# A change to a kernel

A Trainium2 kernel in raw Bass. Each change is traced through the code before it is run; then its result is given, and at the end why.

## The inputs

From the reference program:

~~~python
kernel_name = 'mk_flamingo_gated_d2_seqx_r4_5016f5'
~~~

The reference program's inputs, by name, type and shape:

~~~text
x: float32 [8, 256, 512]
ctx_2048: float32 [8, 256, 512]
g_xattn: float32 [2]
g_ffn: float32 [2]
L0_xattn_Wh: float32 [4, 128, 128]
L0_xattn_wg_w: float32 [512, 512]
L0_xattn_wo_w: float32 [512, 512]
L0_xattn_gn_gamma: float32 [512]
L0_xattn_gn_beta: float32 [512]
L0_ffn_W_up: float32 [512, 512]
L0_ffn_W_down: float32 [512, 512]
L0_ffn_W_gate: float32 [8, 512]
L0_ffn_W_expert: float32 [512, 512]
L1_ffn_w_gate: float32 [512, 64]
L1_ffn_w_shared_up: float32 [512, 256]
L1_ffn_w_shared_down: float32 [128, 512]
L1_ffn_w_up: float32 [64, 512, 128]
L1_ffn_w_down: float32 [64, 64, 512]
~~~

## The kernel

This version passes the check below. Parts that the changes do not touch are left out, as marked.

~~~python
from contextlib import ExitStack
import numpy as np
import concourse.bass as bass
from concourse import mybir
F32 = mybir.dt.float32
BF16 = mybir.dt.bfloat16
U32 = mybir.dt.uint32
ALU = mybir.AluOpType
ACT = mybir.ActivationFunctionType
AX = mybir.AxisListType
P = 128
NB, S, D = 8, 256, 512
T = S // P
NT = NB * T
KC = D // P
# ... lines 16 to 18 left out
G = 4
NG = HS // G
E0 = 8
E1, HE, TOPK, CAP = 64, 64, 6, 256
# ... lines 23 to 42 left out
def build(nc, io, out):
# ... lines 44 to 50 left out
    with ExitStack() as outer:
        def sem(name):
            return outer.enter_context(nc.semaphore(name))
        def sb(name, shape, dt=F32, ctx=outer):
            return ctx.enter_context(nc.sbuf_tensor(name, shape, dt))
# ... lines 56 to 66 left out
        with ExitStack() as mid:
            wg = sb("wg", [P, KC, D], ctx=mid)
            wo = sb("wo", [P, KC, D], ctx=mid)
# ... lines 70 to 119 left out
def pair_weights(v):
    flat = [v[n][:, :, :].rearrange("p k d -> p (k d)") for n in ("wo", "wupT", "wdnT", "wmix", "wg")] + [v["wpair"][:, :]]
# ... lines 122 to 131 left out
def hold(eng, s, n, passed):
    eng.wait_ge(s, n)
    eng.sem_inc(passed, 1)
def setup_and_scores(nc, io, outer, mid, v):
# ... lines 136 to 139 left out
    sb = lambda n, s, d=F32: mid.enter_context(nc.sbuf_tensor(n, s, d))
# ... lines 141 to 172 left out
    def sync(sp):
# ... lines 174 to 206 left out
        weights("wo_in", "wo")
# ... lines 208 to 263 left out
    def vector(dve):
# ... lines 265 to 271 left out
        with dve.Fori(0, NB // 2) as i:
            for u in range(2):
# ... lines 274 to 289 left out
                dve.sem_inc(xn_ok, 1)
                dve.sem_inc(x_free, 1)
# ... lines 292 to 307 left out
    def tensor(pe):
        mm = nc.tensor.matmul
        pe.sem_inc(v_ok, 1)
        pe.sem_inc(xT_mm, 2)
        pe.wait_ge(whT_in, 16)
        for h in range(H0):
            last = mm(pX[:, h * P:(h + 1) * P], whT[:, h, :], whT[:, h, :], start=True, stop=True)
        last.then_inc(gram_mm, 1)
        pe.wait_ge(zero_set, 1)
        for k in range(3):
            mm(pS[k][:, :], zeros[:, 0:P], zeros[:, :], start=True, stop=False, skip_group_check=True)
# ... lines 319 to 326 left out
        def values(i, u):
# ... lines 328 to 331 left out
            for t in range(T):
                for h in range(H0):
                    last = mm(pY[:, t * D + h * P:t * D + (h + 1) * P], cT[u][:, h, t * P:(t + 1) * P], wh[:, h, :], start=True, stop=True)
            last.then_inc(v_mm, 1)
        def queries(i, u):
            pe.wait_ge(xT_ok, at(i, u))
            for h in range(H0):
                last = mm(pX[:, h * S:(h + 1) * S], gram[:, h, :], xnT[u][:, h, :], start=True, stop=True)
            last.then_inc(q_mm, 1)
        def scores(i, u):
            for h in range(H0):
                mm(pS[h // 2][:, (h % 2) * S:(h % 2 + 1) * S], cT[u][:, h, 0:P], qT[:, h, :], start=False, stop=False, skip_group_check=True)
                last = mm(pS[2][:, h * P:(h + 1) * P], cT[u][:, h, P:S], qT[:, h, P:S], start=False, stop=False, skip_group_check=True)
# ... lines 345 to 363 left out
        for k in range(3):
            last = mm(pS[k][:, :], zeros[:, 0:P], zeros[:, :], start=False, stop=True, skip_group_check=True)
# ... lines 366 to 368 left out
F.out0+0 T.S0+1 T.sum1a+2 T.sum1b+2 F.stats+0 T.V4+2 F.norm+0 T.V5+2 T.V6+2 T.Q7+2 F.out1+0 T.S1+1 T.sum1c+2 F.gateA+0 T.add0+2 F.turnA+0 F.turnB+0
R.x0+3 T.S2+1 T.V7+2 T.Z1+2 T.A1+2 R.acc+2 T.add1+2 T.cT+1 F.next+0 F.gateB+0 T.S3+1 T.P0+1 R.stats+2 F.x1a+0 R.keep+2 T.S4+1 T.M0+1 F.x1b+0 T.Q0+1
R.turnA+2 R.norm+2 F.stats2+0 R.turnB+2 F.norm2+0 T.Q1+1 T.V0+1 F.turn2A+0 F.turn2B+0 R.gates+2 T.S5+1 R.top+2 F.best+0 F.mix+0 R.x1+3 T.S6+1 F.upA+0
# ... lines 372 to 376 left out
F.out0/7 R.x0/4 T.S0/6 F.out1/7 T.sum1a/5 F.stats/7 T.add0/5 T.S1/6 F.norm/7 F.gateA/7 T.Q7/5 T.cT/6 T.sum1b/5 F.turnA/7 T.V4/5 T.sum1c/5 T.V5/5
T.S2/6 F.turnB/7 F.gateB/7 T.S3/6 T.P0/6 T.Z1/5 T.V6/5 R.x1/4 T.V7/5 T.S4/6 T.add1/5 T.A1/5 T.M0/6 R.stats/5 F.x1a/7 T.Q0/6 F.x1b/7 T.Q1/6 R.norm/5
F.stats2/7 T.V0/6 R.turnA/5 R.turnB/5 T.V1/6 F.norm2/7 T.S5/6 F.turn2A/7 F.turn2B/7 R.gates/5 T.S6/6 F.keys/7 F.mix/7 R.top/5 F.best/7 T.S7/6 T.P1/6
F.upA/7 T.Q2/6 F.weight/7 F.upB/7 F.expert0/7 T.Q3/6 T.M1/6 R.x2/4 R.weigh/5 F.expert1/7 T.sum0a/6 R.pos/5 T.V2/6 T.sum0b/6 T.Q4/6 R.keep/5 L.load/7 R.slots/5
F.down0/7 T.sum0c/6 T.Q5/6 F.down1/7 T.Q6/6 T.V3/6 T.Z0/6 T.Q7/6 F.stats3/7 R.x3/4 F.norm3/7 T.A0/6 L.V4/6 L.S0/7 L.S1a/7 L.V5/6 T.add0/6 R.x0/5
L.S1b/7 L.S2/7 L.V6/6 L.V7/6 T.cT/7 T.A1/6 L.up0a/7 T.add1/6 R.x1/5 L.S3a/7 L.S4/7 L.S3b/7 L.up0b/7 L.P0/7 R.x2/5 R.stats/6 L.S5/7 L.S6a/7 L.M0/7 L.up0c/7 L.up0d/7
R.norm/6 L.S7/7 L.S6b/7 R.turnA/6 R.turnB/6 R.x3/5 R.acc/5 R.acc/6 L.P1/7 L.Q0/7 R.gates/6 R.keep/6 L.Q1/7 L.V0/7 R.top/6 L.Q2/7 L.M1/7 R.pos/6 L.V1/7 L.Q3/7
R.slots/6 R.x0/6 R.weigh/6 L.V2/7 R.x1/6 R.x2/6 L.Q4/7 L.V3/7 L.A0/7 L.add0/7 L.stats0/7 R.x3/6 L.Q5/7 L.V4/7 L.norm0/7 L.Q6/7 L.V5/7 L.turn0/7 L.Q7/7 L.gates0/7 L.top0/7
# ... lines 385 to 389 left out
LB = NB - 1
LATE = (3, 4, 5, 6)
UPS = tuple(c for c in range(NB) if c not in LATE)
RELEASES = {
    "F.out0": ("n_ok", 2, 1), "F.out1": ("n_ok", 2, 2), "F.turnA": ("yT_ok", 2, 1), "F.turnB": ("yT_ok", 2, 2),
    "F.gateA": ("zT_ok", 2, 1), "F.gateB": ("zT_ok", 2, 2), "F.x1a": ("x1_ok", 2, 1), "F.x1b": ("x1_ok", 2, 2),
# ... lines 396 to 398 left out
    "T.M0": ("mrow_ok", 2, 1), "T.M1": ("mrow_ok", 2, 2), "T.Z0": ("sums_ok", 2, 1), "T.Z1": ("sums_ok", 2, 2),
# ... lines 400 to 402 left out
    "L.pos0": ("route_ok", 1, 1), "L.pos1": ("route_ok", 1, 2), "L.M0": ("mrow_ok", 2, 1), "L.S6b": ("mx_ok", 8, 11),
} | {f"L.up{c}": ("raw_ok", 0, c + 1) for c in range(len(UPS))}
RELEASES["L.up0a"] = RELEASES.pop("L.up0")
PIECES = {name: (i, n, slice(2 * half, 2 * half + 2) if halved else slice(0, G), halved) for i, (name, n, half, halved) in enumerate((
    ("L.S0", 0, 0, False), ("L.S1a", 1, 0, True), ("L.S1b", 1, 1, True), ("L.S2", 2, 0, False), ("L.S3a", 3, 0, True), ("L.S4", 4, 0, False),
    ("L.S3b", 3, 1, True), ("L.S5", 5, 0, False), ("L.S6a", 6, 0, True), ("L.S7", 7, 0, False), ("L.S6b", 6, 1, True)))}
CHOSEN = {("L.V4", 6): 2, ("L.up0a", 7): 3, ("L.M0", 7): 2, ("R.turnA", 6): 3, ("R.turnB", 6): 2}
QUADS = {f"{p}.{u}{n}": (s, n + 1) for u, s in (("S", "mx_ok"), ("Q", "exp_ok")) for n in range(8) for p in "TL" if p + u != "LS"}
def schedule():
    units = [(name, s - lag) for s in range(STEPS) for name, lag in ORDER if 0 <= s - lag < NB]
    units[units.index(("F.gateA", 0))] = ("G.gateA", 0)
    units[units.index(("F.gateB", 0))] = ("G.gateB", 0)
# ... lines 415 to 422 stand in the diff
SCHEDULE = schedule()
def occupants():
    placed, holder, last, kept, lent = {}, [None] * (NW + 1), -1, None, False
    free = lambda old, c: (RELEASES[old][0], RELEASES[old][1] * c + RELEASES[old][2])
    for name, b in SCHEDULE:
        if name == "L.S1a":
            placed[name, b] = [free(*old) for old in holder[0:2]]
            lent = True
# ... lines 431 to 450 left out
    held, lent, waits = ("n_ok", 4), None, {}
# ... lines 452 to 475 left out
def main_loop(nc, io, outer, mid, v):
    sem = lambda n: outer.enter_context(nc.semaphore(n))
    sb = lambda n, s, d=F32: mid.enter_context(nc.sbuf_tensor(n, s, d))
    ident, ident16, ones32, ones16, before16 = (v[n] for n in "ident ident16 ones32 ones16 before16".split())
    mhalf, iota_e, place_e, tg_x, tg_f, AT = (v[n] for n in "mhalf iota_e place_e tg_x tg_f AT".split())
    wg, wo, wupT, wdnT, wmix, wg1, wsu, wsd = (v[n] for n in "wg wo wupT wdnT wmix wg1 wsu wsd".split())
# ... lines 482 to 485 left out
    probs = [put(f"t_probs{k}", [P, G, D], 8 * k) for k in range(NP)]
# ... lines 487 to 489 left out
    psum0 = put("t_psum", [P, G, D], 56)
# ... lines 491 to 498 left out
    zT = put("f_zT", [P, KC, S], 105)
# ... lines 500 to 506 left out
    diag = [put(f"e_diag{u}", [P, TOPK // 2, P], 113 + 1.5 * u) for u in range(2)]
# ... lines 508 to 514 left out
    nmx = two("t_nmx", [P, KC, G])
    nmr = sb("t_nmr", [P, 2, KC, G])
    nmp = sb("t_nmp", [P, KC, G, HD], BF16)
# ... lines 518 to 532 left out
    xaddr = two("r_xaddr", [P, T, TOPK], U32)
    quad = banks[:, 0:G, :]
    pair_b = banks[:, G:G + 2, :]
    work = [banks[:, G + k, :] for k in range(NW + 1)]
    pV = banks[:, G + NW, :]
    def bank(name, b):
        return work[WORK[name, b][0]]
    def out_bank(t, b):
        return quad[:, t, :] if b == 1 else bank(f"F.out{t}", b)
    halves = lambda t: t[:, :].rearrange("p (k s) -> p k s", k=2)
    W = {}
    for name in (
            "o_mm", "nT_mm", "gate_mm", "x1_mm", "x2T_mm", "lg_mm", "up_mm", "ex_mm", "dn_mm",
            "s_mm", "mT_mm", "st_mm", "pv_mm", "z_mm",
            "x4T_mm", "gt_mm", "su_mm", "pos_mm",
            "f_chain", "t_chain", "r_chain",
            "f_var", "f_rstd_ok", "n_ok", "zT_ok", "x1_ok", "x2n_ok", "gap_ok", "mix_ok", "e_ok", "x2_ok", "q_ok",
            "mx_ok", "nmp_ok", "sum_ok", "sums_ok", "att_ok", "x3_ok",
            "r_var", "r_rstd_ok", "x4n_ok", "m_ok", "route_ok", "shT_ok",
            "yT_ok", "x2T_ok", "uT_ok", "egap_ok", "mrow_ok", "exp_ok", "kept_ok", "x4T_ok", "top_ok", "mark_ok", "etop_ok", "raw_ok", "es_ok",
            "zero_ok",
            "nr_kept", "nr_in", "x_in", "xnT_in", "val_in", "cT_in", "key_in0", "key_in1", "accst0", "accst1", "acc_in", "xscat0", "xscat1", "xs_zero", "y_zero"):
        W[name] = sem("b_" + name)
    last = lambda b, t: b + 1 + t
    def tiles(b, t):
        return (range(T), slice(0, T), b + 1) if t is None else ((t,), slice(t, t + 1), last(b, t))
    def load_front(sp, b):
        sp.wait_ge(stored[b % 2], 2 * 16 * (b // 2 + 1))
        if b:
            sp.wait_ge(W["o_mm"], 2 * b)
        sp.dma_start(val[:, :, :], v_d[b, :, :].rearrange("p (t d) -> p t d", t=T)).then_inc(W["val_in"], 16)
# ... lines 564 to 610 left out
    def gpsimd(pool):
        g_ = nc.gpsimd
        g_.memset(nmp[:, :, :, :], 0.0).then_inc(W["zero_ok"], 1)
        g_.memset(cum16[0][:, :], 0.0).then_inc(W["zero_ok"], 1)
        pool.wait_ge(at_done, 4)
        for u in range(2):
            g_.iota(tokk[u], pattern=[[TOPK * P, T], [1, TAG]], base=u * TOPK * S - NOWHERE, channel_multiplier=TOPK,
                    allow_small_or_imprecise_dtypes=True).then_inc(W["zero_ok"], 1)
            g_.iota(topf[u][:, :, TOPK:TAG], pattern=[[0, T], [1, TAG - TOPK]], base=E1, channel_multiplier=0,
                    allow_small_or_imprecise_dtypes=True).then_inc(W["zero_ok"], 1)
        def f_rsqrt(k):
            def stage(b):
                pool.wait_ge(W["f_var"], nth_norm(b, k))
                g_.tensor_tensor(rstdF[:, :], vepsF[:, :], mhalf[:, :], ALU.pow).then_inc(W["f_rstd_ok"], 1)
# ... lines 625 to 629 left out
            def stage(b):
                pool.wait_ge(W["r_var"], last(b, t))
                g_.tensor_tensor(rstdR[:, t:t + 1], vepsR[:, t:t + 1], mhalf[:, t:t + 1], ALU.pow).then_inc(W["r_rstd_ok"], 1)
            return stage
        def sum_up(g, n):
            s = KC * g + n
            def stage(b):
# ... lines 637 to 648 left out
                for q in range(G):
# ... lines 650 to 653 left out
            def stage(b):
                pool.wait_ge(W["att_ok"], 2 * b + g + 1)
                since(pool, W[f"accst{b % 2}"], 16 * (b // 2))
                g_.tensor_tensor(acc[b % 2][:, g, :], xs[b % 2][:, g, :], att[:, :], ALU.add).then_inc(W["x3_ok"], 1)
            return stage
        def send_row(b, t, k):
            g_.indirect_dma_start(out=xs_d, out_offset=bass.IndirectOffsetOnAxis(ap=xaddr[b % 2][:, t, k:k + 1], axis=0),
                                  in_=normR[b % 2][:, t, :], in_offset=None, bounds_check=E1 * CAP - 1,
                                  oob_is_err=False).then_inc(W[f"xscat{b % 2}"], 16)
        def send_rows(n):
            def stage(b):
                if n == 0:
                    pool.wait_ge(W["route_ok"], b + 1)
                    if b == 0:
                        pool.wait_ge(W["xs_zero"], 16 * PAIRS)
                per = T * TOPK // 4
                for j in range(n * per, (n + 1) * per):
                    send_row(b, j // TOPK, j % TOPK)
            return stage
        def last_rows(t, first, end):
            def stage(b):
                pool.wait_ge(W["route_ok"], last(b, t))
                for k in range(first, end):
                    send_row(b, t, k)
            return stage
        steps({"R.stats": r_rsqrt, "F.stats": f_rsqrt(1), "F.stats2": f_rsqrt(2), "F.stats3": f_rsqrt(3),
               "T.add0": add(0), "T.add1": add(1), "T.sum0a": sum_up(0, 1), "T.sum0b": sum_up(0, 2), "T.sum0c": sum_up(0, 3),
               "T.sum1a": sum_up(1, 1), "T.sum1b": sum_up(1, 2), "T.sum1c": sum_up(1, 3),
               "R.x0": send_rows(0), "R.x1": send_rows(1), "R.x2": send_rows(2), "R.x3": send_rows(3),
               "L.stats0": last_rsqrt(0), "L.stats1": last_rsqrt(1),
               "L.rows0a": last_rows(0, 0, 4), "L.rows0b": last_rows(0, 4, TOPK), "L.rows1": last_rows(1, 0, TOPK)})
    def scalar(act):
        A = nc.scalar.activation
        act.wait_ge(consts_ok, 5)
        def f_affine(half):
            def stage(b):
                if b == 0:
                    act.wait_ge(v["gate_in"], 16 * 3)
                act.wait_ge(W["nT_mm"], 2 * b + half + 1)
                p = halves(bank(f"F.turn{'AB'[half]}", b))
                for j in range(2):
                    k = 2 * half + j
                    done = A(hT[:, k, :], p[:, j, :], ACT.Identity, bias=beta[:, k:k + 1], scale=gamma[:, k:k + 1])
                done.then_inc(W["yT_ok"], 1)
            return stage
        def f_turn2(half):
            def stage(b):
                act.wait_ge(W["x2T_mm"], 2 * b + half + 1)
                A(normT[:, 2 * half:2 * half + 2, :], halves(bank(f"F.turn2{'AB'[half]}", b)), ACT.Copy).then_inc(W["x2T_ok"], 1)
            return stage
        def f_best(b):
            act.wait_ge(W["gap_ok"], b + 1)
            p = halves(bank("F.mix", b))
# ... lines 707 to 709 left out
        def f_up(half):
            def stage(b):
                act.wait_ge(W["up_mm"], 2 * b + half + 1)
                A(hT[:, 2 * half:2 * half + 2, :], halves(bank(f"F.up{'AB'[half]}", b)), ACT.Relu).then_inc(W["uT_ok"], 1)
            return stage
        def rows_of(g):
            def stage(b):
                act.wait_ge(W["mT_mm"], 2 * b + g + 1)
                A(mrow[g][:, :], bank(f"{'TL'[b == LB]}.M{g}", b)[:, :].bitcast(BF16)[:, 0:D], ACT.Copy).then_inc(W["mrow_ok"], 1)
# ... lines 719 to 721 left out
            def stage(b):
                e = 8 * b + s
                since(act, W["pv_mm"], e - NP + 1)
                before = 2 * b + g - 1
                since(act, W["sum_ok"], 3 * before + (1, 1, 2, 3)[n])
                act.wait_ge(W["st_mm"], e + 1)
                A(probs[s % NP][:, :, :], quad[:, :, :], ACT.Exp, scale=SCALE1).then_inc(W["exp_ok"], 1)
            return stage
        def last_exps(n):
            def stage(b):
                act.wait_ge(W["pv_mm"], 8 * b - NP + n + 1)
                act.wait_ge(W["st_mm"], 8 * b + n + 1)
                A(probs[n % NP][:, :, :], quad[:, :, :], ACT.Exp, scale=SCALE1).then_inc(W["exp_ok"], 1)
            return stage
        def keep(g):
            def stage(b):
                act.wait_ge(W["pv_mm"], 8 * b + 4 * g + 4)
                since(act, W["x3_ok"], 2 * b + g)
                A(att[:, :], pV[:, :], ACT.Copy).then_inc(W["kept_ok"], 1)
            return stage
        def r_turn(half):
            def stage(b):
                act.wait_ge(W["x4T_mm"], 2 * b + half + 1)
                since(act, W["nr_kept"], 16 * b)
                A(normRT[:, 2 * half:2 * half + 2, :], halves(bank(f"R.turn{'AB'[half]}", b)), ACT.Copy).then_inc(W["x4T_ok"], 1)
            return stage
        def r_exps(part):
            def stage(b):
                each, ts, n = tiles(b, part)
                act.wait_ge(W["top_ok"], n)
                A(etop[:, ts, :], top[:, ts, :], ACT.Exp, scale=-1.0).then_inc(W["etop_ok"], 1)
                act.wait_ge(W["etop_ok"], 2 * n - 1)
                A(etop[:, ts, :], etop[:, ts, :], ACT.Identity, bias=ones32[:, 0:1]).then_inc(W["etop_ok"], 1)
            return stage
        def last_turn(t):
            def stage(b):
                act.wait_ge(W["x4T_mm"], 2 * b + t + 1)
                act.wait_ge(W["nr_kept"], 16 * b)
                A(normRT[:, :, t * P:(t + 1) * P], bank(f"L.turn{t}", b)[:, :].rearrange("p (k s) -> p k s", k=KC), ACT.Copy).then_inc(W["x4T_ok"], 1)
# ... lines 761 to 765 left out
        fills = [(xs_d, p, "xs_zero") for p in range(PAIRS)] + [(y_d, p, "y_zero") for p in range(NB * S * TOPK // (P * HC))]
# ... lines 767 to 772 left out
        stages = {"F.turnA": f_affine(0), "F.turnB": f_affine(1), "F.turn2A": f_turn2(0), "F.turn2B": f_turn2(1), "F.best": f_best,
                  "F.upA": f_up(0), "F.upB": f_up(1), "T.M0": rows_of(0), "T.M1": rows_of(1), "T.V3": keep(0), "T.V7": keep(1),
                  "R.turnA": r_turn(0), "R.turnB": r_turn(1), "R.pos": r_exps(None),
                  "L.M0": rows_of(0), "L.M1": rows_of(1), "L.V3": keep(0), "L.V7": keep(1)}
# ... lines 777 to 784 left out
        for name in ["T.M0", "T.M1"] + [f"T.Q{s}" for s in range(NG * KC)]:
            stages[name] = clearing(stages[name], lambda b: b < 2)
        def shared_raw(c):
            def stage(b):
                act.wait_ge(W["su_mm"], c + 1)
                A(raw[c], bank(f"L.up{c}" if c else "L.up0a", b)[:, :], ACT.Copy).then_inc(W["raw_ok"], 1)
# ... lines 791 to 795 left out
    def vector(dve):
# ... lines 797 to 823 left out
        def f_gate(half):
            def stage(b):
                dve.wait_ge(W["yT_ok"], 2 * b + half + 1)
                dve.wait_ge(W["gate_mm"], 2 * b + half + 1)
                V.scalar_tensor_tensor(out=zT[:, 2 * half:2 * half + 2, :], in0=halves(quad[:, G - 1 - half, :] if b == 0 else bank(f"F.gate{'AB'[half]}", b)), scalar=0.0,
                                       in1=hT[:, 2 * half:2 * half + 2, :], op0=ALU.max, op1=ALU.mult).then_inc(W["zT_ok"], 1)
            return stage
        def f_res1(t):
            def stage(b):
                dve.wait_ge(W["x1_mm"], 2 * b + t + 1)
                if t == 0:
                    dve.wait_ge(W["x_in"], 16 * (b + 1))
                V.scalar_tensor_tensor(out=xs[b % 2][:, t, :], in0=bank(f"F.x1{'ab'[t]}", b)[:, :], scalar=tg_x[:, 0:1],
                                       in1=xin[:, t, :], op0=ALU.mult, op1=ALU.add).then_inc(W["x1_ok"], 1)
# ... lines 838 to 849 left out
        def f_best(b):
            dve.wait_ge(W["lg_mm"], b + 1)
            p = halves(bank("F.mix", b))
# ... lines 853 to 855 left out
        def f_weight(b):
            dve.wait_ge(W["egap_ok"], b + 1)
            x, p = xs[b % 2], halves(bank("F.mix", b))
# ... lines 859 to 864 left out
        def f_expert(t):
            def stage(b):
                x = xs[b % 2]
                dve.wait_ge(W["ex_mm"], 2 * b + t + 1)
                V.scalar_tensor_tensor(out=x[:, t, MIX:D], in0=bank(f"F.expert{t}", b)[:, 0:D - MIX], scalar=rw[:, t:t + 1],
                                       in1=x[:, t, MIX:D], op0=ALU.mult, op1=ALU.add).then_inc(W["e_ok"], 1)
            return stage
        def f_down(t):
            def stage(b):
                x = xs[b % 2]
                dve.wait_ge(W["dn_mm"], 2 * b + t + 1)
                dve.wait_ge(W["mix_ok"], 2 * b + t + 1)
                dve.wait_ge(W["e_ok"], 2 * b + t + 1)
                V.scalar_tensor_tensor(out=x[:, t, :], in0=bank(f"F.down{t}", b)[:, :], scalar=tg_f[:, 0:1], in1=x[:, t, :],
                                       op0=ALU.mult, op1=ALU.add).then_inc(W["x2_ok"], 1)
# ... lines 880 to 893 left out
            def stage(b):
                dve.wait_ge(W["s_mm"], 8 * b + n + 1)
                if m == 0:
                    since(dve, W["nmp_ok"], 2 * b + g - 1)
                V.tensor_reduce(nmx[g][:, m, :], quad[:, :, :], axis=AX.X, op=ALU.max, negate=True).then_inc(W["mx_ok"], 1)
# ... lines 899 to 902 left out
            def stage(b):
                dve.wait_ge(W["s_mm"], 8 * b + i + 1)
                V.tensor_reduce(nmx[g][:, m, qs], (pair_b if halved else quad)[:, :, :], axis=AX.X, op=ALU.max, negate=True).then_inc(W["mx_ok"], 1)
            return stage
        def parts(g):
            def stage(b):
                dve.wait_ge(W["mx_ok"], 8 * b + (KC * (g + 1) if b < LB else (7, 11)[g]))
                dve.wait_ge(W["zero_ok"], 1)
                since(dve, W["mT_mm"], 2 * b + g)
                link("t", V.tensor_copy(nmp[:, :, :, 0], nmx[g][:, :, :]))
                link("t", V.tensor_tensor(nmr[:, 0, :, :], nmx[g][:, :, :], nmp[:, :, :, 0], ALU.subtract))
                link("t", V.tensor_copy(nmp[:, :, :, 1], nmr[:, 0, :, :]))
                link("t", V.tensor_tensor(nmr[:, 1, :, :], nmr[:, 0, :, :], nmp[:, :, :, 1], ALU.subtract))
                V.tensor_copy(nmp[:, :, :, 2], nmr[:, 1, :, :]).then_inc(W["nmp_ok"], 1)
            return stage
        def attended(g):
            def stage(b):
# ... lines 920 to 924 left out
                z = bank(f"T.Z{g}" if by_pool else f"L.V{KC * g}", b)
# ... lines 926 to 936 left out
            def stage(b):
                dve.wait_ge(W["att_ok"], 2 * b + g + 1)
                dve.wait_ge(W[f"accst{b % 2}"], 16 * (b // 2))
                V.tensor_tensor(acc[b % 2][:, g, :], xs[b % 2][:, g, :], att[:, :], ALU.add).then_inc(W["x3_ok"], 1)
# ... lines 941 to 948 left out
            def stage(b):
                dve.wait_ge(W["x3_ok"], 2 * b + t + 1)
                link("r", V.bn_stats(stR[:, t, :], acc[b % 2][:, t, :]))
                link("r", V.bn_aggr(mvR[:, t, :], stR[:, t, :]))
                V.tensor_scalar(vepsR[:, t:t + 1], mvR[:, t, 1:2], LN_EPS, None, ALU.add).then_inc(W["r_var"], 1)
            return stage
        def next_tokens(b):
            V.tensor_scalar(tokk[b % 2], tokk[b % 2], float(2 * TOPK * S), None, ALU.add)
        def last_norm(t):
            def stage(b):
                dve.wait_ge(W["r_rstd_ok"], last(b, t))
                if t == 0:
                    dve.wait_ge(W[f"xscat{b % 2}"], 16 * T * TOPK * (b // 2))
                    dve.wait_ge(W["x4T_mm"], 2 * b)
                V.tensor_scalar(normR[b % 2][:, t, 0:D], acc[b % 2][:, t, :], mvR[:, t, 0:1], rstdR[:, t:t + 1],
                                ALU.subtract, ALU.mult).then_inc(W["x4n_ok"], 1)
                if t == 0:
                    next_tokens(b)
            return stage
        def r_norm(b):
            dve.wait_ge(W["r_rstd_ok"], b + 1)
            since(dve, W[f"xscat{b % 2}"], 16 * T * TOPK * (b // 2))
# ... lines 971 to 976 left out
        def r_top(part):
            def stage(b):
                each, ts, n = tiles(b, part)
                if b == 0:
                    dve.wait_ge(W["zero_ok"], 6)
                dve.wait_ge(W["gt_mm"], n)
                gates = lambda t: bank("R.gates", b) if part is None else bank(f"L.gates{t}", b)
# ... lines 984 to 994 left out
                for t in each:
                    ins = V.tensor_copy(topf[b % 2][:, t, 0:TOPK], found(t)[:, 0:TOPK].bitcast(U32))
# ... lines 997 to 1013 left out
        def r_slots(part):
            def stage(b):
# ... lines 1016 to 1019 left out
                held = bank("R.pos" if part is None else f"L.pos{part}", b)
# ... lines 1021 to 1027 left out
                if part != 1:
                    since(dve, W[f"xscat{u}"], 16 * T * TOPK * (b // 2))
                V.tensor_scalar(xaddr[u][:, ts, :], slot8[:, :, 0:TOPK], -1.0, float(ROWS_END), ALU.mult, ALU.add).then_inc(W["route_ok"], 1)
            return stage
        def r_weigh(part):
            def stage(b):
                each, ts, n = tiles(b, part)
                dve.wait_ge(W["etop_ok"], 2 * n)
                link("r", V.reciprocal(sig[:, ts, :], etop[:, ts, :]))
                link("r", V.tensor_reduce(wsum[:, 0, ts], sig[:, ts, 0:TOPK], axis=AX.X, op=ALU.add))
                link("r", V.reciprocal(wsum[:, 1, ts], wsum[:, 0, ts]))
                for t in each:
                    V.tensor_scalar(comb_all[:, b * T + t, :], sig[:, t, 0:TOPK], wsum[:, 1, t:t + 1], tg_f[:, 1:2], ALU.mult, ALU.mult)
            return stage
        stages = {"G.gateA": f_gate(0), "G.gateB": f_gate(1), "F.stats": f_stats, "F.norm": f_norm, "F.stats2": f_stats2, "F.norm2": f_norm2, "F.best": f_best, "F.weight": f_weight,
# ... lines 1043 to 1045 left out
        for t in range(T):
            stages[f"F.gate{'AB'[t]}"] = f_gate(t)
            stages[f"F.x1{'ab'[t]}"] = f_res1(t)
# ... lines 1049 to 1061 left out
    def tensor(pe):
        mm, tr = nc.tensor.matmul, nc.tensor.transpose
        def open_bank(name, b):
            k, before = WORK[name, b]
            if before:
                pe.wait_ge(W[before[0]], before[1])
            return work[k]
# ... lines 1069 to 1072 left out
        def transposes(dst, src, half, ready, first):
            for t in range(T):
                pe.wait_ge(ready, first + t)
                for j in range(2):
                    k = 2 * half + j
                    ins = tr(dst[:, j * S + t * P:j * S + (t + 1) * P], src[:, t, k * P:(k + 1) * P], ident[:, :])
            return ins
        def by_rows(dst, lhs, w, t, ready=None, first=0):
            for k in range(KC):
                if ready and k % 2 == 0:
                    pe.wait_ge(ready, first + k // 2)
                ins = mm(dst, lhs[:, k, t * P:(t + 1) * P], w[:, k, :], start=(k == 0), stop=(k == KC - 1))
            return ins
        def by_features(dst, w, rhs, half, ready=None, first=0):
            for j in range(2):
                o = 2 * half + j
                for k in range(KC):
                    if ready and j == 0 and k % 2 == 0:
                        pe.wait_ge(ready, first + k // 2)
                    ins = mm(dst[:, j * S:(j + 1) * S], w[:, k, o * P:(o + 1) * P], rhs[:, k, :], start=(k == 0), stop=(k == KC - 1))
            return ins
        def f_out(s):
            def stage(b):
# ... lines 1096 to 1101 left out
                dst = quad[:, s, :] if b == 1 else open_bank(f"F.out{s}", b)
                for h in range(H0):
                    for t in range(T):
                        ins = mm(dst[:, h * P:(h + 1) * P], AT[:, t, h, s * P:(s + 1) * P],
# ... lines 1106 to 1108 left out
        def f_turn(half):
            def stage(b):
                transposes(open_bank(f"F.turn{'AB'[half]}", b), norm, half, W["n_ok"], 2 * b + 1).then_inc(W["nT_mm"], 1)
            return stage
        def f_gate(half):
            def stage(b):
                if half == 0:
                    pe.wait_ge(W["xnT_in"], 16 * (b + 1))
                by_features(open_bank(f"F.gate{'AB'[half]}", b), wg, xnT, half).then_inc(W["gate_mm"], 1)
            return stage
        def gate_part(j):
            def stage(b):
                dst = open_bank("F.gateB", b) if j == 0 else bank("F.gateB", b)
                o = 2 + j
                for k in range(KC):
                    ins = mm(dst[:, j * S:(j + 1) * S], wg[:, k, o * P:(o + 1) * P], xnT[:, k, :], start=(k == 0), stop=(k == KC - 1))
# ... lines 1125 to 1136 stand in the diff
        def first_gate(b):
            pe.wait_ge(W["xnT_in"], 16)
            pe.wait_ge(v["gate_in"], 16 * 3)
            by_features(quad[:, G - 1, :], wg, xnT, 0).then_inc(W["gate_mm"], 1)
        def second_gate(b):
            by_features(quad[:, G - 2, :], wg, xnT, 1).then_inc(W["gate_mm"], 1)
        def f_x1(t):
            def stage(b):
                if b == 0:
                    pe.wait_ge(v["wo_in"], 16)
                by_rows(open_bank(f"F.x1{'ab'[t]}", b)[:, :], zT, wo, t, W["zT_ok"], 2 * b + 1).then_inc(W["x1_mm"], 1)
            return stage
        def f_turn2(half):
            def stage(b):
                transposes(open_bank(f"F.turn2{'AB'[half]}", b), norm, half, W["x2n_ok"], 2 * b + 1).then_inc(W["x2T_mm"], 1)
            return stage
        def f_mix(b):
            if b == 0:
                pe.wait_ge(v["ffn_in"], 16 * 3)
            dst = halves(open_bank("F.mix", b))
            for t in range(T):
                ins = by_rows(dst[:, t, :], normT, wmix[:, :, 0:D // 2], t, W["x2T_ok"], 2 * b + 1)
            ins.then_inc(W["lg_mm"], 1)
        def f_up(half):
            def stage(b):
                if b == 0:
                    pe.wait_ge(v["ffn_in"], 16 * 3)
                by_features(open_bank(f"F.up{'AB'[half]}", b), wupT, normT, half, W["x2T_ok"], 2 * b + 1).then_inc(W["up_mm"], 1)
            return stage
        def f_expert(t):
            def stage(b):
                pe.wait_ge(W["x2T_ok"], 2 * b + 2)
                by_rows(open_bank(f"F.expert{t}", b)[:, 0:D - MIX], normT, wmix[:, :, D // 2:EX], t).then_inc(W["ex_mm"], 1)
            return stage
        def f_down(t):
            def stage(b):
                by_rows(open_bank(f"F.down{t}", b)[:, :], hT, wdnT, t, W["uT_ok"], 2 * b + 1).then_inc(W["dn_mm"], 1)
            return stage
        def scores(n):
            g, m = n // KC, n % KC
            def stage(b):
                if m == 0:
                    pe.wait_ge(W["q_ok"], 2 * b + g + 1)
                if n == 0:
                    pe.wait_ge(W[f"key_in{b % 2}"], 16 * (b // 2 + 1))
                open_quad(f"T.S{n}", b)
                for q in range(G):
                    r = slice(q * HD, (q + 1) * HD)
                    ins = mm(quad[:, q, :], qry[b % 2][r, g, m * P:(m + 1) * P], key[b % 2][r, g, :], start=True, stop=True)
                ins.then_inc(W["s_mm"], 1)
            return stage
        def last_scores(name):
            i, n, qs, halved = PIECES[name]
            g, m = n // KC, n % KC
            def stage(b):
# ... lines 1192 to 1199 left out
                dst = pair_b if halved else quad
                for q in range(qs.start, qs.stop):
                    r = slice(q * HD, (q + 1) * HD)
                    ins = mm(dst[:, q - qs.start, :], qry[b % 2][r, g, m * P:(m + 1) * P], key[b % 2][r, g, :], start=True, stop=True)
                ins.then_inc(W["s_mm"], 1)
            return stage
        def last_weighted(s):
            g, n = s // KC, s % KC
            def stage(b):
# ... lines 1209 to 1215 left out
                z = open_bank(f"L.V{s}", b) if n == 0 else bank(f"L.V{KC * g}", b)
                for q in range(G):
                    r = (g * G + q) * HD
                    mm(pV[q * HD:(q + 1) * HD, :], cT[:, n, r:r + HD], probs[s % NP][:, q, :], start=(n == 0), stop=(n == KC - 1))
                for q in range(G):
                    ins = mm(z[q * HD:(q + 1) * HD, :], ones32[:, :], probs[s % NP][:, q, :], start=(n == 0), stop=(n == KC - 1))
                ins.then_inc(W["pv_mm"], 1)
            return stage
        def rows_of(g):
            def stage(b):
                pe.wait_ge(W["nmp_ok"], 2 * b + g + 1)
                dst = open_bank(f"{'TL'[b == LB]}.M{g}", b)[:, :].bitcast(BF16)
                for m in range(KC):
                    ins = tr(dst[:, m * P:(m + 1) * P], nmp[:, m, :, :].rearrange("p h k -> p (h k)"), ident16[:, :])
                ins.then_inc(W["mT_mm"], 1)
            return stage
        def shifted(s):
            g, n = s // KC, s % KC
            def stage(b):
# ... lines 1235 to 1237 left out
                for q in range(G):
                    r = slice(q * HD, (q + 1) * HD)
                    mm(quad[:, q, :], key[b % 2][r, g, n * P:(n + 1) * P], qry[b % 2][r, g, :], start=True, stop=False)
                for q in range(G):
                    r = slice(q * HD, q * HD + 3)
                    ins = mm(quad[:, q, :], ones16[r, :], mrow[g][r, :], start=False, stop=True)
                ins.then_inc(W["st_mm"], 1)
            return stage
        def weighted(s):
            g, n = s // KC, s % KC
            def stage(b):
                pe.wait_ge(W["exp_ok"], 8 * b + s + 1)
                if s == 0:
                    pe.wait_ge(W["cT_in"], 16 * (b + 1))
                if n == 0:
                    since(pe, W["kept_ok"], 2 * b + g)
                for q in range(G):
                    r = (g * G + q) * HD
                    ins = mm(pV[q * HD:(q + 1) * HD, :], cT[:, n, r:r + HD], probs[s % NP][:, q, :], start=(n == 0), stop=(n == KC - 1))
                ins.then_inc(W["pv_mm"], 1)
            return stage
        def sums(g):
            def stage(b):
                dst = open_bank(f"T.Z{g}", b)
                pe.wait_ge(W["sum_ok"], 3 * (2 * b + g) + 3)
                for q in range(G):
                    ins = mm(dst[q * HD:(q + 1) * HD, :], ones32[:, :], psum0[:, q, :], start=True, stop=True)
                ins.then_inc(W["z_mm"], 1)
            return stage
        def r_turn(half):
            def stage(b):
                if b == 0:
                    pe.wait_ge(v["route_in"], 16 * 3)
                transposes(open_bank(f"R.turn{'AB'[half]}", b), normR[b % 2], half, W["x4n_ok"], 2 * b + 1).then_inc(W["x4T_mm"], 1)
            return stage
        def r_gates(b):
            pe.wait_ge(W["x4T_ok"], 2 * b + 2)
            dst = open_bank("R.gates", b)
            for t in range(T):
                ins = by_rows(dst[:, t * E1:(t + 1) * E1], normRT, wg1, t)
            ins.then_inc(W["gt_mm"], 1)
        def last_turn(t):
            def stage(b):
                pe.wait_ge(W["x4n_ok"], 2 * b + t + 1)
                dst = open_bank(f"L.turn{t}", b)
                for k in range(KC):
                    ins = tr(dst[:, k * P:(k + 1) * P], normR[b % 2][:, t, k * P:(k + 1) * P], ident[:, :])
                ins.then_inc(W["x4T_mm"], 1)
            return stage
        def last_gates(t):
            def stage(b):
                pe.wait_ge(W["x4T_ok"], 2 * b + t + 1)
                by_rows(open_bank(f"L.gates{t}", b)[:, 0:E1], normRT, wg1, t).then_inc(W["gt_mm"], 1)
            return stage
        def last_pos(t):
            def stage(b):
                pe.wait_ge(W["m_ok"], last(b, t))
                dst = open_bank(f"L.pos{t}", b)
                mm(dst[:, 0:E1], before16[:, :], chosen16[:, t, :], start=True, stop=False)
                if t == 1:
                    mm(dst[:, 0:E1], ones16[:, :], chosen16[:, 0, :], start=False, stop=False)
                mm(dst[:, 0:E1], ones16[:, :], cum16[b % 2][:, :], start=False, stop=True).then_inc(W["pos_mm"], 1)
            return stage
# ... lines 1301 to 1306 stand in the diff
        def first_shared_up(c):
            j = c // 2
            def stage(b):
                if c == 0:
                    pe.wait_ge(W["nr_in"], 16 * (len(UPS) - 1))
                    pe.wait_ge(W["kept_ok"], 2 * b)
                    open_bank("L.up0a", b)
                for k in range(2 * (c % 2), 2 * (c % 2) + 2):
                    ins = mm(bank("L.up0a", b)[:, j * S:(j + 1) * S], wsu[:, k, j * P:(j + 1) * P], nrT[0][:, k, :], start=(k == 0), stop=(k == KC - 1))
                if c == 3:
                    ins.then_inc(W["su_mm"], 1)
            return stage
        def r_pos(b):
            pe.wait_ge(W["m_ok"], b + 1)
            dst = open_bank("R.pos", b)
            for t in range(T):
                mm(dst[:, t * E1:(t + 1) * E1], before16[:, :], chosen16[:, t, :], start=True, stop=False)
                if t == 1:
                    mm(dst[:, t * E1:(t + 1) * E1], ones16[:, :], chosen16[:, 0, :], start=False, stop=False)
                ins = mm(dst[:, t * E1:(t + 1) * E1], ones16[:, :], cum16[b % 2][:, :], start=False, stop=True)
            ins.then_inc(W["pos_mm"], 1)
        stages = {"G.first": first_gate, "G.second": second_gate, "F.mix": f_mix, "T.M0": rows_of(0), "T.M1": rows_of(1), "T.Z0": sums(0), "T.Z1": sums(1),
                  "R.gates": r_gates, "R.pos": r_pos, "L.M0": rows_of(0), "L.M1": rows_of(1)}
        for t in range(T):
            c = "AB"[t]
            stages[f"F.out{t}"] = stages[f"G.out{t}"] = f_out(t)
            stages[f"F.turn{c}"] = f_turn(t)
            stages[f"F.gate{c}"] = f_gate(t)
            stages[f"F.x1{'ab'[t]}"] = f_x1(t)
# ... lines 1336 to 1345 left out
        for c in range(4):
            stages[f"L.up0{'abcd'[c]}"] = first_shared_up(c)
        for n in range(KC * NG):
            stages[f"L.V{n}"] = last_weighted(n)
            stages[f"T.S{n}"] = scores(n)
            stages[f"T.Q{n}"] = stages[f"L.Q{n}"] = shifted(n)
            stages[f"T.V{n}"] = weighted(n)
# ... lines 1353 to 1360 stand in the diff
    return dict(sync=sync, gpsimd=gpsimd, scalar=scalar, vector=vector, tensor=tensor)
def ring_turns(banks, tiles, halves):
    fills = []
    turns = lambda p: [("turn", p, e, t) for e in range(tiles // halves) for t in range(halves)]
    downs = lambda p: [("down", p, t, e) for t in range(halves) for e in range(tiles // halves)]
    for p in (0, 1):
        fills += turns(p)
# ... lines 1368 to 1372 left out
    before = {f: (copied(*fills[i - banks]), halves * fills[i - banks][1] + fills[i - banks][2] + 1)
              for i, f in enumerate(fills) if i >= banks}
# ... lines 1375 to 1379 left out
def experts(nc, io, out, outer, mid, v):
    XB, OB, WB = 4, 4, 6
    HC = HT * 2
    HALF = TOPK // 2
    sem = lambda n: outer.enter_context(nc.semaphore(n))
    sb = lambda n, s, d=F32: mid.enter_context(nc.sbuf_tensor(n, s, d))
# ... lines 1386 to 1389 left out
    found = sb("e_found", [P, HC, TOPK])
    place = sb("e_place", [P, HC])
    gate = sb("e_gate", [2 * HE, CAP])
    hT = [sb(f"e_hT{u}", [2 * HE, CAP]) for u in range(2)]
    W, xg, eo, xT, acc, diag, shT, wsd, raw, tg_f = (v[n] for n in "W xg eo xT e_acc diag shT wsd raw tg_f".split())
# ... lines 1395 to 1401 left out
    slot_of, before = ring_turns(len(ring), HC, HT)
# ... lines 1403 to 1414 left out
    def sync(sp):
# ... lines 1416 to 1430 left out
        def load_part(j):
# ... lines 1432 to 1434 left out
            sp.dma_start(parts[u][:, 0:HALF, :], y_d[i * P * TOPK:(i + 1) * P * TOPK, :].rearrange("(p k) d -> p k d", k=TOPK)[:, h * HALF:(h + 1) * HALF, :]).then_inc(part_in[u], 16)
        for u in range(2):
            sp.wait_ge(W[f"xscat{u}"], 16 * T * TOPK * (NB // 2))
# ... lines 1438 to 1458 left out
    def gpsimd(pool):
        g_ = nc.gpsimd
        for p in range(PAIRS):
            u = p % OB
            pool.wait_ge(id_ok, p + 1)
            for t in range(HT):
                pool.wait_ge(oA_ok, HT * p + t + 1)
                pool.wait_ge(oB_ok, HT * p + t + 1)
                for e in range(2):
                    n = HT * e + t
                    g_.indirect_dma_start(out=y_d, out_offset=bass.IndirectOffsetOnAxis(ap=ids[:, HC * p + n:HC * p + n + 1], axis=0),
                                          in_=eo[u][:, n, :], in_offset=None, bounds_check=NB * S * TOPK - 1,
                                          oob_is_err=False).then_inc(y_sent[u], 16)
    def scalar(act):
# ... lines 1473 to 1477 left out
        def gated(p, e):
            act.wait_ge(up_mm[e], p + 1)
            since(act, h_ok, 2 * p - 1 + e)
            A(gate[e * HE:(e + 1) * HE, :], pU[e][(1 - e) * HE:(2 - e) * HE, 0:CAP], ACT.Silu).then_inc(gate_ok[e], 1)
# ... lines 1482 to 1486 left out
        act.wait_ge(W["y_zero"], 16 * (NB * S * TOPK // (P * HC)))
# ... lines 1488 to 1525 left out
    def vector(dve):
# ... lines 1527 to 1531 left out
        def identify(p):
            x = xg[p % XB]
            for e in range(2):
                ns = slice(HT * e, HT * (e + 1))
                ins = V.scalar_tensor_tensor(out=found[:, ns, :], in0=x[:, ns, D:D + TOPK], scalar=float(2 * p + e),
                                             in1=x[:, ns, D + TAG:D + TAG + TOPK], op0=ALU.is_equal, op1=ALU.mult)
# ... lines 1538 to 1542 left out
        def hidden(p):
            for e in range(2):
# ... lines 1545 to 1548 left out
                V.tensor_tensor(hT[p % 2][r, :], pU[e][r, 0:CAP], gate[r, :], ALU.mult).then_inc(h_ok, 1)
# ... lines 1550 to 1600 left out
    def tensor(pe):
        mm, tr = nc.tensor.matmul, nc.tensor.transpose
# ... lines 1603 to 1608 left out
        def transpose(p, e):
# ... lines 1610 to 1612 left out
            for t in range(HT):
                dst = open_ring("turn", p, e, t)
                for k in range(KC):
                    last = tr(dst[:, k * P:(k + 1) * P], xg[u][:, HT * e + t, k * P:(k + 1) * P], ident[:, :])
                last.then_inc(T_mm, 1)
        def up(p, e):
# ... lines 1619 to 1624 left out
            for k in range(KC):
                last = mm(pU[e][:, 0:CAP], wu[u][:, e, k, :], xT[p % 3][:, e, k, :], start=(k == 0), stop=(k == KC - 1))
            last.then_inc(up_mm[e], 1)
        def down(p, t):
# ... lines 1629 to 1631 left out
            dst = [open_ring("down", p, t, e) for e in range(2)]
            for e in range(2):
                last = mm(dst[e][:, :], hT[p % 2][HE * e:HE * (e + 1), t * P:(t + 1) * P], wd[u][HE * e:HE * (e + 1), :],
# ... lines 1635 to 1656 left out
        def halves(i):
# ... lines 1658 to 1667 left out
            mm(pD[i % HC][:, :], shT[:, i // T, (i % T) * P:(i % T + 1) * P], wsd[:, :], start=True, stop=False)
            pe.wait_ge(part_in[u], 16 * uses(j, XB + OB))
            pe.wait_ge(diag_ok, i + 1)
            for k in range(HALF):
                last = mm(pD[i % HC][:, :], diag[i % 2][:, k, :], parts[u][:, k, :], start=False, stop=(k == HALF - 1))
            last.then_inc(half_mm, 1)
        def late_up(n):
# ... lines 1675 to 1679 left out
            for j in range(2):
                for k in range(KC):
                    last = mm(pU[n % 2][:, j * S:(j + 1) * S], wsu[:, k, j * P:(j + 1) * P], lateT[n][:, k, :],
# ... lines 1683 to 1731 left out
~~~

## The check

Each version is built for the chip and then run in the instruction-level simulator with its race detector on. The run must end, and the outputs must be finite and agree with the reference within bounds. A version can fail by a data race, a semaphore race, a deadlock, NaN or inf, wrong values, a read of memory that it has not written, or a refusal by the build. The simulator fills memory that was never written with NaN and refuses most reads of bytes that still belong to an earlier tile.

## Change 1, to the kernel above

~~~diff
--- before.py
+++ after.py
@@ -415,8 +415,8 @@
     units.insert(units.index(("F.out1", 0)) + 1, ("G.second", 0))
     early = {("F.x1b", 0): (("G.out0", 1), ("G.out1", 1)), ("F.weight", 0): (("F.stats", 1), ("F.norm", 1)),
              ("F.norm3", 0): (("F.turnA", 1), ("F.turnB", 1), ("F.gateA", 1)),
-             ("T.S0", 0): (("G.gate0", 1),), ("T.S1", 0): (("G.gate1", 1), ("F.gateB", 1)), ("T.S2", 0): (("F.x1a", 1),),
-             ("T.S3", 0): (("G.x1b0", 1),), ("T.S4", 0): (("F.x1b", 1),), ("T.M0", 0): (("G.x1b1", 1),)}
+             ("T.S0", 0): (("G.gate0", 1),), ("T.S1", 0): (("G.gate1", 1), ("F.gateB", 1)), ("T.S2", 0): (("G.x1a0", 1),),
+             ("T.S3", 0): (("G.x1a1", 1), ("F.x1a", 1)), ("T.M0", 0): (("G.x1b0", 1),), ("T.Q0", 0): (("G.x1b1", 1), ("F.x1b", 1))}
     moved = [(f"F.{n}", 1) for n in ("out0", "out1", "stats", "norm", "turnA", "turnB", "gateA", "gateB", "x1a", "x1b")]
     units = [u for unit in units if unit not in moved for u in (unit, *early.get(unit, ()))]
     return [("G.first", 0)] + units + ENDING
@@ -1125,12 +1125,13 @@
                 if j == 1:
                     ins.then_inc(W["gate_mm"], 1)
             return stage
-        def x1_part(j):
-            def stage(b):
-                dst = open_bank("F.x1b", b) if j == 0 else bank("F.x1b", b)
+        def x1_part(t, j):
+            def stage(b):
+                name = f"F.x1{'ab'[t]}"
+                dst = open_bank(name, b) if j == 0 else bank(name, b)
                 pe.wait_ge(W["zT_ok"], 2 * b + 1 + j)
                 for k in range(2 * j, 2 * j + 2):
-                    ins = mm(dst[:, :], zT[:, k, P:2 * P], wo[:, k, :], start=(k == 0), stop=(k == KC - 1))
+                    ins = mm(dst[:, :], zT[:, k, t * P:(t + 1) * P], wo[:, k, :], start=(k == 0), stop=(k == KC - 1))
                 if j == 1:
                     ins.then_inc(W["x1_mm"], 1)
             return stage
@@ -1301,6 +1302,7 @@
         def shared_up(c):
             def stage(b):
                 if UPS[c] == LB:
+                    pe.wait_ge(W[f"xscat{b % 2}"], 16 * (T * TOPK * (b // 2) + TOPK + 4))
                     pe.wait_ge(W["x4T_ok"], 2 * b + 2)
                 by_features(open_bank(f"L.up{c}", b), wsu, normRT if UPS[c] == LB else nrT[c], 0).then_inc(W["su_mm"], 1)
             return stage
@@ -1353,8 +1355,8 @@
         for name in PIECES:
             stages[name] = last_scores(name)
         for j in range(2):
-            stages[f"G.gate{j}"], stages[f"G.x1b{j}"] = gate_part(j), x1_part(j)
-        for name in ("F.gateB", "F.x1b"):
+            stages[f"G.gate{j}"], stages[f"G.x1a{j}"], stages[f"G.x1b{j}"] = gate_part(j), x1_part(0, j), x1_part(1, j)
+        for name in ("F.gateB", "F.x1a", "F.x1b"):
             stages[name] = unless(1, stages[name])
         steps(stages)
     v.update(W=W, quad=quad, work=work, pV=pV, xg=xg, eo=eo, xT=xT, e_acc=e_acc, diag=diag, shT=shT, raw=raw)
~~~

### Trace

1. Hunks in order.
   - Hunk 1, `early`: `("F.x1a", 1)` becomes `G.x1a0` after `T.S2`, then `G.x1a1` and `F.x1a` after `T.S3`. `G.x1b0` moves to after `T.M0`. `G.x1b1` and `F.x1b` move to after `T.Q0`. This touches work banks, `x1_mm`, `x1_ok` and engine order.
   - Hunk 2, `x1_part(t, j)`: bank name and columns of `zT` now depend on t.
   - Hunk 3, `shared_up`: a PE wait on `xscat{b % 2}` before `x4T_ok`, for `UPS[c] == LB` only.
   - Hunk 4: `G.x1a{j}` and `G.x1b{j}` are registered, and `F.x1a` on PE is wrapped by `unless(1, ...)`.

2. Hunk 1, positions. At step 1, `ORDER` gives for batch 0: T.S2, T.cT, (F.next of batch 1), T.S3, T.P0, T.S4, T.M0, T.Q0. Items of lag 2 and 3 do not exist yet. The new sequence is therefore T.S2, G.x1a0, T.cT, F.next, T.S3, G.x1a1, F.x1a, T.P0, T.S4, T.M0, G.x1b0, T.Q0, G.x1b1, F.x1b. Every moved unit appears exactly once, since `moved` removes x1a and x1b of batch 1 and `early` puts each back.

3. Can an opened bank be claimed by another unit before its F-name is placed? PE opens x1a at G.x1a0, but `F.x1a` stands after T.S3. Between them stand T.cT, F.next and T.S3; T.S3 writes `quad`, and no work-bank name for T.cT or F.next appears in the printed code. PE opens x1b at G.x1b0, and only T.Q0, which writes `quad`, stands before `F.x1b`. No name printed with a work bank falls in either gap. The rotation itself, in `occupants`, is left out.

4. Is there a deadlock in the new order? Vector runs T.S3, F.x1a, T.P0, T.S4, F.x1b. F.x1a waits `x1_mm` >= 3, which G.x1a1 raises after PE's T.S3. G.x1a1 waits `zT_ok` >= 4, raised by vector's F.gateB of batch 1, earlier after T.S1. T.P0 then raises `nmp_ok` to 1, PE's T.M0 waits for that 1, and ACT's T.M0 waits `mT_mm` 1 from it. T.S4 on vector needs PE's T.S4, which follows G.x1a1. F.x1b waits `x1_mm` >= 4, which G.x1b1 gives after T.Q0. T.Q0 waits on nothing in the printed lines that comes from F.x1b. The chain has no cycle there.

5. If the work banks rotate, what changes hands? The order gateA, gateB, x1a, x1b, M0 becomes gateA, gateB, x1a, M0, x1b. M0 would then wait on gateA's release, `zT_ok` 3, and x1b on gateB's, `zT_ok` 4. Both are produced before either opener. The following turn2 and mix openings inherit releases from x1a, M0 and x1b, all raised by units that stand ahead of those openings in the schedule. The names and releases printed show no obstacle.

6. Hunk 2, data. For t=0, j=0: k = 0, 1, rows `zT[:, k, 0:128]`, `start` at k=0, wait `zT_ok` >= 3. For j=1: k = 2, 3, wait `zT_ok` >= 4, `stop` at k=3, `x1_mm` becomes 3. For t=1 the columns are 128:256 and `x1_mm` becomes 4. Each group stays open in its own work bank while T.S3 or T.Q0 writes the quad banks; the Trainium skill's PSUM page confines `first_mm` clearing to the bank written, so partial sums survive. The rewrite of `zT` for batch 2 is on vector after its F.x1b of batch 1, which waits `x1_mm` 4. Hunk 4 makes PE skip `F.x1a` at batch 1, so `x1_mm` is not raised twice. `wo_in` was awaited by PE at batch 0.

7. Hunk 3, numbers. `UPS` is (0, 1, 2, 7), so the wait is in L.up3 with b = 7. The semaphore is `xscat1`, threshold 16 * (12 * 3 + 6 + 4) = 16 * 46 = 736. Batches 1, 3 and 5 send 12 rows each, 36 DMAs or 576. Batch 7 sends `last_rows(0, 0, 4)`, `last_rows(0, 4, TOPK)` and `last_rows(1, 0, TOPK)`: 4 + 2 + 6 = 12, ending at 768. The threshold asks for 10 of the 12.

8. Is it settled which ten? All twelve use `.then_inc(W[f"xscat{b % 2}"], 16)` on one semaphore. Inside `last_rows` the only wait is `route_ok` at `last(b, t)`, 8 or 9, given by vector's `r_slots`. No printed Pool wait holds the last two rows until PE has passed 736, nor does any row wait for an earlier row. Row transfers of `L.rows1` go out six in a loop with nothing between them, and rows of tile 0 may still be in flight.

9. Does one queue make the order definite? The Trainium skill's DMA page says that DMAs through the same engine are not ordered in completion, and that with two DMAs in flight on one semaphore the later one's engine increments can fill the count meant for the earlier. So 736 can be met by increments of the eleventh or twelfth row, in many combinations, with early rows unfinished.

10. How do the other waits on this semaphore compare? `last_norm` and `r_norm` wait 16 * 12 * (b // 2), the total of all earlier batches of that parity, before the rows of batch b can be sent. `experts` waits 16 * 12 * 4, the total. At those points no surplus increment can exist. The new wait is the only printed one on `xscat` below the number that may be outstanding.

11. What does the wait protect? `shared_up` reads `normRT` and `wsu`, which `x4T_ok` covers; neither is written by the scatter. So no data goes wrong, but the wait itself is still ambiguous.

12. Could it hang? Ten rows need four from tile 1, which need `route_ok` 9, hence `L.pos1` and `L.gates1` on PE. If L.up3 stood ahead of them on PE, that would be a cycle. The ending lines that place L.up3, L.pos1 and the row units are left out, so this stays open.

13. Weighing. The schedule move and the split of x1a hold together on the printed lines. The partial wait at 736 of 768 on a semaphore shared by twelve unordered DMAs can be met by different increments, whatever the hidden placement, unless PE gates the last rows, which no printed line does. The forecast is a semaphore race, with a deadlock as second possibility.

Verdict before the run: it fails with a semaphore race (chance of passing: 17 in 100).

### Result

The version failed with a semaphore race.

~~~text
SemaphoreRace: PE (I-8638) waits for semaphore $212 b_xscat1 >= 736, which can be met by Pool (I-1209) (incremented it to 592), Pool (I-1212) (incremented it to 608), Pool (I-1215) (incremented it to 624), Pool (I-1218) (incremented it to 640), Pool (I-1224) (incremented it to 656), Pool (I-1227) (incremented it to 672), Pool (I-1231) (incremented it to 688), Pool (I-1234) (incremented it to 704), Pool (I-1237) (incremented it to 720), Pool (I-1240) (incremented it to 736) and also by Pool (I-1215) (incremented it to 624), Pool (I-1218) (incremented it to 640), Pool (I-1224) (incremented it to 656), Pool (I-1227) (incremented it to 672), Pool (I-1231) (incremented it to 688), Pool (I-1234) (incremented it to 704), Pool (I-1237) (incremented it to 720), Pool (I-1240) (incremented it to 736), Pool (I-1243) (incremented it to 752), Pool (I-1246) (incremented it to 768): on hardware the wait
~~~

## Why change 1 failed

Another version passed the same check. Against the failing version:

~~~diff
--- before.py
+++ after.py
@@ -550,7 +550,7 @@
             "mx_ok", "nmp_ok", "sum_ok", "sums_ok", "att_ok", "x3_ok",
             "r_var", "r_rstd_ok", "x4n_ok", "m_ok", "route_ok", "shT_ok",
             "yT_ok", "x2T_ok", "uT_ok", "egap_ok", "mrow_ok", "exp_ok", "kept_ok", "x4T_ok", "top_ok", "mark_ok", "etop_ok", "raw_ok", "es_ok",
-            "zero_ok",
+            "zero_ok", "rows_begun",
             "nr_kept", "nr_in", "x_in", "xnT_in", "val_in", "cT_in", "key_in0", "key_in1", "accst0", "accst1", "acc_in", "xscat0", "xscat1", "xs_zero", "y_zero"):
         W[name] = sem("b_" + name)
     last = lambda b, t: b + 1 + t
@@ -675,6 +675,8 @@
                 pool.wait_ge(W["route_ok"], last(b, t))
                 for k in range(first, end):
                     send_row(b, t, k)
+                    if (t, k) == (T - 1, TOPK // 2):
+                        pool.sem_inc(W["rows_begun"], 1)
             return stage
         steps({"R.stats": r_rsqrt, "F.stats": f_rsqrt(1), "F.stats2": f_rsqrt(2), "F.stats3": f_rsqrt(3),
                "T.add0": add(0), "T.add1": add(1), "T.sum0a": sum_up(0, 1), "T.sum0b": sum_up(0, 2), "T.sum0c": sum_up(0, 3),
@@ -1302,7 +1304,7 @@
         def shared_up(c):
             def stage(b):
                 if UPS[c] == LB:
-                    pe.wait_ge(W[f"xscat{b % 2}"], 16 * (T * TOPK * (b // 2) + TOPK + 4))
+                    pe.wait_ge(W["rows_begun"], 1)
                     pe.wait_ge(W["x4T_ok"], 2 * b + 2)
                 by_features(open_bank(f"L.up{c}", b), wsu, normRT if UPS[c] == LB else nrT[c], 0).then_inc(W["su_mm"], 1)
             return stage
~~~

The fault is the added line `pe.wait_ge(W[f"xscat{b % 2}"], 16 * (T * TOPK * (b // 2) + TOPK + 4))`. With b = 7 it asks for 16 * (36 + 10) = 736. Batches 1, 3 and 5 leave `xscat1` at 576, and batch 7 then issues 4 + 2 + 6 = 12 row scatters, each `.then_inc(W[f"xscat{b % 2}"], 16)`, up to 768. Nothing orders their completions, so any ten of the twelve can meet the wait. The message prints two such sets: I-1209 to I-1240, and I-1215 to I-1246.

The deciding rule, that one wait must not be open to different increments, comes from the message. The DMA page supports it: DMAs through one engine are not ordered in completion, and two in flight on one semaphore can fill each other's count.

The repair declares `rows_begun`, raises it once by `pool.sem_inc` when (t, k) = (1, 3), the tenth row, and makes PE wait for 1. This cures the ambiguity, but now marks issue rather than landing.

On a chip the old wait would also be ambiguous, yet in the printed code it guards no data: `shared_up` reads `normRT`, ordered by `x4T_ok`, while the scatter reads `normR` and writes `xs_d`. So likely only the checker objects; not run on a chip.

The trace in hindsight. Steps 7 to 9 decided it: 736 recounts as 16 * 46, against 576 + 192 = 768, and the second set in the message omits the first two rows, as step 9 allowed.

Step 11 goes beyond the printed lines in "`normRT` and `wsu`, which `x4T_ok` covers": the printed increments of `x4T_ok` are ACT's copies into `normRT`. They follow PE's wait on `route_in` in `r_turn`, but whether that load includes `wsu` is not printed. Its finding that the scatter writes neither stands.

Step 12 left a cycle open. The passing version still makes PE wait for the tenth row, which needs `route_ok` 9, so that cycle is absent from the schedule. Its pass also leaves the moved x1 halves of steps 2 to 6 without a failure in the simulator.

Steps 3, 4 and 5 leaned on left-out lines: `occupants` and the waits of `shifted`.

To carry over. When a change adds a wait on a semaphore shared by several DMAs in flight, compare its threshold with the total that can be issued by then: a partial count of unordered DMAs is a race even if the wait guards no data. To time work by how far issue has gone, one single increment by the issuing engine is unambiguous, but it does not show that the data has landed.
